# A change to a kernel

A Trainium2 kernel in raw Bass. Each change is traced through the code before it is run; then its result is given, and at the end why.

## The inputs

From the reference program:

~~~python
kernel_name = 'mk_recurrent_d2_jaxref_r8_0a98ec'
~~~

The reference program's inputs, by name, type and shape:

~~~text
L0_attn_x: float32 [4, 512, 256]
L0_attn_wq: float32 [256, 2048]
L0_attn_wk: float32 [256, 512]
L0_attn_wv: float32 [256, 64]
L0_attn_wo: float32 [256, 256]
L0_ffn_w_gate_up: float32 [2048, 256]
L0_ffn_w_proj: float32 [256, 1024]
L1_attn_Wq: float32 [256, 256]
L1_attn_bq: float32 [256]
L1_attn_Wk: float32 [256, 256]
L1_attn_bk: float32 [256]
L1_attn_Wv: float32 [256, 256]
L1_attn_bv: float32 [256]
L1_attn_Wo: float32 [256, 256]
L1_attn_bo: float32 [256]
L1_ffn_W0: float32 [1024, 256]
L1_ffn_bias0: float32 [1024]
L1_ffn_W1: float32 [256, 1024]
L1_ffn_bias1: float32 [256]
~~~

## The kernel

This version passes the check below. Parts that the changes do not touch are left out, as marked.

~~~python
import numpy as np
import concourse.bass as bass
from concourse import mybir
from contextlib import ExitStack
F32 = mybir.dt.float32
F32R = mybir.dt.float32r
BF16 = mybir.dt.bfloat16
F16 = mybir.dt.float16
ALU = mybir.AluOpType
ACT = mybir.ActivationFunctionType
AX = mybir.AxisListType
P = 128
B, SEQ, DIM = 4, 512, 256
TT = SEQ // P
DC = DIM // P
EPS = 1e-5
NH, NKV, DQK, DV = 16, 4, 128, 16
REP = NH // NKV
WIN, FRONT = 64, 32
SCALE0 = 1.0 / float(np.sqrt(np.float32(DQK)))
QT = 32
NT = P // QT
# ... lines 23 to 25 left out
SLOT = 32
DVE1 = DV + 1
HID = 1024
HC = HID // P
GS = 64
EPS_RMS = float(np.finfo(np.float32).eps)
HD = 16
# ... lines 33 to 44 stand in the diff
    def __init__(self, sem, per):
        self.sem, self.per = sem, per
    def at(self, b, count):
        return b * self.per + count
def misc_jobs(b):
    jobs = []
    for s in range(NKV * TT):
# ... lines 52 to 59 stand in the diff
    order = [(0, name) for name in front + [("v0",)]]
    for b in range(B):
        following = [(b + 1, name) for name in front] if b + 1 < B else []
# ... lines 63 to 69 stand in the diff
        if name[0] in PLACED:
            bank[b, name] = PLACED[name[0]][name[-1] % len(PLACED[name[0]])]
# ... lines 72 to 74 left out
    before, last = {}, {}
    for job in order:
# ... lines 77 to 82 stand in the diff
def ffn_at(b, s):
    per_unit = FFN_LATER if b else FFN_FIRST
    n = sum(per_unit[:s])
# ... lines 86 to 91 left out
def build(nc, A, out):
    ctx = ExitStack()
    with ctx:
        def sb(name, shape, dt=F32):
            return ctx.enter_context(nc.sbuf_tensor(name, shape, dt))
        def sem(name):
            return ctx.enter_context(nc.semaphore(name))
        def sig(name, per):
            return Signal(sem(name), per)
# ... lines 101 to 104 left out
        wpT = sb("wpT", [P, HC, DIM])
        w1q_sb = sb("w1q_sb", [P, DC, DIM])
        w1k_sb = sb("w1k_sb", [P, DC, DIM])
        w1v_sb = sb("w1v_sb", [P, DC, DIM])
# ... lines 109 to 115 stand in the diff
        b1_bc = sb("b1_bc", [P, DIM])
        cos_sb = sb("cos_sb", [P, SEQ])
        sin_sb = sb("sin_sb", [P, SEQ])
# ... lines 119 to 124 left out
        X = sb("X", [P, 2, TT, DIM])
        xnT = sb("xnT", [P, DC, SEQ])
        xnT_hi = sb("xnT_hi", [P, DC, SEQ], F32R)
        xnT_lo = sb("xnT_lo", [P, DC, SEQ], F32R)
# ... lines 129 to 132 left out
        H = sb("H", [P, HC, SEQ])
        th = sb("th", [P, 2, SEQ])
        H16 = H[:, :, :].bitcast(F16)
        V0 = sb("V0", [P, TT, NKV * DVE1])
        VW = sb("VW", [P, NWIN, NKV * DVE1])
# ... lines 138 to 147 stand in the diff
        KT_AT, Q_AT, SW_AT, KW_AT, SM_AT, PT_AT = 0, 1024, 5120, 6144, 7680, 8704
# ... lines 149 to 151 left out
        def cut(at, *dims):
            n = int(np.prod(dims))
            names = "abcd"[:len(dims)]
            v = region[:, at:at + n]
            if len(dims) == 1:
                return v
            return v.rearrange(f"p ({' '.join(names)}) -> p {' '.join(names)}",
                               **{c: d for c, d in zip(names, dims)})
# ... lines 160 to 168 left out
        sq = cut(SQ_AT, 2, SEQ)
        F = cut(SQ_AT, TT, DIM)
        TE0 = cut(KT_AT, TT, DIM)
        P1 = cut(0, 8, SEQ)
        Tn = cut(4096, 2, HD, GH * (S16 // 2))
        Y = cut(7680, 2, SEQ)
# ... lines 175 to 182 stand in the diff
        PG = PIECE // GS
        TERN_ORDER = [0, 4, 2, 1, 5, 3]
        x_slot1 = X[:, 1, :, :].rearrange("p t d -> p (t d)")
# ... lines 186 to 193 left out
        small = H[:, HC - 1, :]
        tsum = [small[:, 0 + 40 * i:0 + 40 * i + PG] for i in range(NPIECE)]
        tthr = [small[:, 16 + 40 * i:16 + 40 * i + PG] for i in range(NPIECE)]
        tscl = [small[:, 32 + 40 * i:32 + 40 * i + PG // 2].bitcast(BF16) for i in range(NPIECE)]
# ... lines 198 to 204 stand in the diff
        at = {job: n for n, job in enumerate(order)}
# ... lines 206 to 211 stand in the diff
            k = (n - WIDE_FROM) % 6
            return t_ring[k] if k < 3 else s_ring[(4 * NH - 6 + k) % 3]
        misc_full = sem("misc_full")
        L0S, L1S = NKV * TT, 4 * NH
        s_full = sig("s_full", L0S + L1S)
        L0T = NKV * TT
        t_full = sig("t_full", L0T + L1S)
# ... lines 219 to 226 stand in the diff
        tables_loaded = sem("tables_loaded")
# ... lines 228 to 231 left out
        const_set = sem("const_set")
# ... lines 233 to 238 left out
        xnT_ready = sig("xnT_ready", 2 * DC)
# ... lines 240 to 261 left out
        sg_step = sig("sg_step", 2 * TT)
# ... lines 263 to 277 stand in the diff
        wt_full, wt_freed = sem("wt_full"), sem("wt_freed")
# ... lines 279 to 281 left out
        tern_step = [sem("tern_dve"), sem("tern_pool")]
# ... lines 283 to 289 stand in the diff
                "xt": lambda: [(xlo_ready, n + 1)],
                "xh": lambda: [(xnT_ready, DC + n + 1)],
# ... lines 292 to 294 left out
                "gate": lambda: [(gate_done, n + 1)],
# ... lines 296 to 305 stand in the diff
        def misc(b, name):
            return misc_bank[bank_of[b, name]]
        def misc_take(pe, b, name):
            if before[b, name]:
                b0, earlier = before[b, name]
                for signal, count in released(earlier):
                    pe.wait_ge(signal.sem, signal.at(b0, count))
        def misc_done(ins, name):
            ins.then_inc(misc_full, 1)
        def misc_wait(eng, b, name):
            eng.wait_ge(misc_full, at[b, name] + 1)
# ... lines 317 to 323 left out
        TURN_UNITS = (3, 6)
# ... lines 325 to 332 left out
        def _(sp):
            def load_x(b):
                if b == 1:
                    sp.wait_ge(f_part, 2 * N_F)
                if b >= 2:
                    sp.wait_ge(out_stored[b % 2].sem, out_stored[b % 2].at(b // 2, 0))
                sp.dma_start(X[:, b % 2], A["x"][b].rearrange("(t p) d -> p t d", p=P))\
                    .then_inc(x_loaded[b % 2].sem, 16)
            def load_wrope(b, r):
                if r >= 5:
                    sp.wait_ge(cos_done.sem, cos_done.at(b, r - 4))
                elif b:
# ... lines 345 to 381 stand in the diff
            def load_windows(b):
                sp.wait_ge(v0_stored.sem, v0_stored.at(b, 16))
                for k in range(SPAN // QT):
                    src = v_rows[WIN + k * QT:WIN + k * QT + NWIN * QT].rearrange("(n p) d -> p n d", p=QT)
                    sp.dma_start(VW[k * QT:(k + 1) * QT, :, :], src).then_inc(vw_loaded.sem, 16)
                front = v_rows[0:FRONT].unsqueeze(1).broadcast_to([FRONT, NWIN, NKV * DVE1])
                sp.dma_start(VW[SPAN:P, :, :], front).then_inc(vw_loaded.sem, 16)
            def store(b, t):
                sp.wait_ge(x2_ready.sem, x2_ready.at(b, t + 1))
                sp.dma_start(out[b, t * P:(t + 1) * P, :], X[:, b % 2, t, :])\
                    .then_inc(out_stored[b % 2].sem, 16)
            def load_piece(n):
                i, rows = TERN_ORDER[n], PIECE // DIM
                if n >= 4:
                    sp.wait_ge(tern_act, 3 * (0 if n == 4 else 2) + 1)
# ... lines 397 to 402 left out
            def load_ffn1(n):
                if n == 0:
                    sp.wait_ge(tern_act, 3 * 4 + 1)
                else:
                    sp.wait_ge(f_part, 2 * n)
# ... lines 408 to 422 left out
            for b in range(B):
# ... lines 424 to 439 left out
                if b + 1 < B:
# ... lines 441 to 450 stand in the diff
                store(B - 1, t)
            for k in range(2):
                sp.wait_ge(out_stored[k].sem, out_stored[k].at(B // 2, 0))
        @block.gpsimd
        def _(pool):
            def chunks(ap):
                return ap.rearrange("(c p) n -> p c n", p=P)
            def rotate(b, r):
                g, i = r // 5, r % 5
                dst = rotated(g, i)
# ... lines 461 to 504 left out
            for b in range(B):
# ... lines 506 to 509 left out
                if b == 0:
                    for dst, src in ((w1q_sb, "w1q"), (w1k_sb, "w1k"), (w1v_sb, "w1v")):
                        pool.dma_start(dst[:, :, :], chunks(A[src])).then_inc(w1_loaded, 16)
# ... lines 513 to 529 left out
        def _(act):
            act.dma_start(ident[:, :], A["ident"]).then_inc(ident_loaded, 16)
            for dst, src in ((cos_sb, "cos"), (sin_sb, "sin")):
# ... lines 533 to 539 stand in the diff
            act.dma_start(wo0_sb[:, :, :], A["wo0"].rearrange("(c p) n -> p c n", p=P)).then_inc(w_loaded, 16)
            def prepare(n):
                i = TERN_ORDER[n]
                own = i >= NGU
                act.wait_ge(tern_loaded[i], 16)
                if turn(i):
                    act.wait_ge(tern_ready[own], turn(i))
                nc.scalar.activation(tern_w[own], tern_raw[i], ACT.Copy).then_inc(tern_act, 1)
                act.wait_ge(tern_act, 3 * n + 1)
                nc.scalar.activation(tern_a[own], tern_w[own], ACT.Abs).then_inc(tern_act, 1)
                nc.scalar.activation(tern_s[own], tern_w[own], ACT.Sign).then_inc(tern_act, 1)
            prepare(0)
            prepare(1)
            def turned_weights(k):
# ... lines 554 to 556 left out
                if n < 8:
                    dst = wguT[:, n % 2, (n // 2) * 512:(n // 2) * 512 + 512]
# ... lines 559 to 562 left out
                nc.scalar.activation(dst, src, ACT.Copy).then_inc(wt_freed, 1)
# ... lines 564 to 593 left out
            def key_windows(b, g):
                act.wait_ge(rope_done.sem, rope_done.at(b, 5 * g + 1))
                if g:
                    act.wait_ge(s_full.sem, s_full.at(b, TT * g))
                keys = kT[:, g % 2, :]
                for k in range(SPAN // QT):
                    src = keys[:, WIN + k * QT:WIN + k * QT + NWIN * QT].rearrange("p (n j) -> p n j", j=QT)
                    nc.scalar.activation(kW[:, :, k * QT:(k + 1) * QT], src, ACT.Copy).then_inc(kw_ready.sem, 1)
                front = keys[:, 0:FRONT].unsqueeze(1).broadcast_to([P, NWIN, FRONT])
                nc.scalar.activation(kW[:, :, SPAN:P], front, ACT.Copy).then_inc(kw_ready.sem, 1)
            def exps(b, u):
                for i in range(NT):
                    act.wait_ge(mx0_done.sem, mx0_done.at(b, NT * u + i + 1))
                    nc.scalar.activation(Sm[:, u % 2, i, :], Sm[:, u % 2, i, :], ACT.Exp,
                                         bias=nb0[:, u % 2, i:i + 1], scale=-1.0)\
                        .then_inc(p0_ready.sem, 1)
            def turned_outputs(b, c):
                misc_wait(act, b, ("ot", c))
                nc.scalar.activation(OT0[:, c, :], misc(b, ("ot", c))[:, :], ACT.Copy).then_inc(ot_ready.sem, 1)
            def half_tanh(b, i):
                misc_wait(act, b, ("gate", i))
                if b or i >= 2:
# ... lines 616 to 630 stand in the diff
                    swap(b, r)
            front(0)
            for b in range(B):
                if b == 0:
                    prepare(2)
                    act.wait_ge(w_loaded, 16 * N_W)
                    nc.scalar.activation(bo_bc[:, :], bo_bc[:, :], ACT.Copy, scale=0.5).then_inc(bo_halved, 1)
# ... lines 638 to 659 left out
                for t in range(TT):
                    act.wait_ge(f_ready.sem, f_ready.at(b, t + 1))
                    nc.scalar.activation(TE0[:, t, :], F[:, t, :], ACT.Tanh, scale=0.5)\
# ... lines 663 to 698 stand in the diff
        def _(pe):
            pe.wait_ge(ident_loaded, 16)
            def turn_weights(k):
# ... lines 702 to 709 left out
                dst = misc(*order[turn_job(k)])[:, 0:256].bitcast(BF16)
                for j in range(4):
                    if n < 8:
                        row = (n // 2) * 4 + j
                        src = tern_q[:, row * DIM + (n % 2) * P:row * DIM + (n % 2) * P + P]
                    else:
                        at_ = 2 * HID * DIM // P + (j % 2) * HID + (2 * (n - 8) + j // 2) * P
                        src = tern_q[:, at_:at_ + P]
                    mm = nc.tensor.transpose(dst[:, j * P:(j + 1) * P], src, identb[:, :])
                mm.then_inc(wt_full, 1)
# ... lines 720 to 807 left out
            def token_rows(b, name, lhs, rhs, n):
                misc_take(pe, b, name)
                for c in range(n):
                    mm = nc.tensor.matmul(misc(b, name)[:, 0:DIM], lhs(c), rhs(c),
# ... lines 812 to 818 left out
            pe.wait_ge(tables_loaded, 16 * N_TAB)
            values0(0)
            for b in range(B):
                def ffn_job(kind, i):
                    name, col = (kind, i), (kind == "up") * HID + i * P
                    misc_take(pe, b, name)
                    for n, (part, c) in enumerate((part, c) for part in (xnT_hi, xnT_lo) for c in range(DC)):
                        mm = nc.tensor.matmul(misc(b, name)[:, :], wguT[:, c, col:col + P], part[:, c, :],
                                              start=(n == 0), stop=(n == 2 * DC - 1))
# ... lines 828 to 834 stand in the diff
                    for c in range(HC):
                        mm = nc.tensor.matmul(misc(b, ("proj", t))[:, 0:DIM], H[:, c, t * P:(t + 1) * P],
                                              wpT[:, c, :], start=(c == 0), stop=(c == HC - 1))
                    return mm
                for s in range(NKV * TT + 2):
                    if s == NKV * TT:
                        pe.wait_ge(h_ready.sem, h_ready.at(b, HC))
                        projected(0)
                    if s < NKV * TT:
# ... lines 844 to 848 left out
                        if b == 0 and s in TURN_UNITS:
                            first = 6 * TURN_UNITS.index(s)
                            for k in range(6):
                                turn_weights(first + k)
                            pe.wait_ge(wt_freed, first + 6)
# ... lines 854 to 890 left out
                        mm = nc.tensor.matmul(misc(b, ("qk", j))[:, cols], w[:, c, (j // 2) * P:(j // 2 + 1) * P],
                                              xnT[:, c, cols], start=(c == 0), stop=(c == DC - 1))
                    if h == 1:
                        misc_done(mm, ("qk", j))
                def values1(j):
                    misc_take(pe, b, ("v1", j))
                    for t in range(2):
                        tok = (2 * j + t) * P
                        for c in range(DC):
                            mm = nc.tensor.matmul(misc(b, ("v1", j))[:, t * DIM:(t + 1) * DIM],
# ... lines 901 to 904 left out
                pe.wait_ge(xnT_ready.sem, xnT_ready.at(b, DC + 1))
# ... lines 906 to 909 left out
                pe.wait_ge(xnT_ready.sem, xnT_ready.at(b, DC + 2))
# ... lines 911 to 914 left out
                def up1_job(i):
                    name = ("dup", i)
                    misc_take(pe, b, name)
                    for n, (k, c) in enumerate((k, c) for k in range(3) for c in range(DC)):
                        mm = nc.tensor.matmul(misc(b, name)[:, :], w0T[:, k, c, i * P:(i + 1) * P],
# ... lines 920 to 968 stand in the diff
                        pe.wait_ge(o_step.sem, o_step.at(b, 3 * (NKV + g - 1) + 1))
                    for h in range(GH):
                        n = 4 * GH * g + GH * k + h
                        mm = nc.tensor.matmul(o_bank[h * SLOT:h * SLOT + DVE1, :], V1[:, k, GH * g + h, :],
# ... lines 973 to 1012 stand in the diff
                if b + 1 < B:
                    front(b + 1)
                pe.wait_ge(y_ready.sem, y_ready.at(b, 2))
                for t in range(TT):
                    rows = slice(t * P, (t + 1) * P)
                    token_rows(b, ("wo1", t), lambda c: Y[:, c, rows], lambda c: wo1_sb[:, c, :], 2)
                if b + 1 < B:
# ... lines 1020 to 1029 stand in the diff
            nc.vector.memset(V1[:, :, :, HD:DVE1], 1.0).then_inc(const_set, 1)
            nc.vector.memset(o_bank[:, :], 0.0).then_inc(const_set, 1)
            def scales(i):
                n = TERN_ORDER.index(i)
# ... lines 1034 to 1041 left out
            def quantise(i):
# ... lines 1043 to 1051 left out
                nc.vector.tensor_tensor(q, w, a, ALU.add).then_inc(tern_ready[0], 1)
# ... lines 1053 to 1172 left out
            def gate_of(b, layer, t, f):
                TE = (TE0, TE1)[layer]
                dve.wait_ge(te_ready.sem, te_ready.at(b, layer * TT + t + 1))
                nc.vector.scalar_tensor_tensor(out=TE[:, t, :], in0=TE[:, t, :], scalar=1.0, in1=f,
                                               op0=ALU.add, op1=ALU.mult).then_inc(g_ready.sem, 1)
# ... lines 1178 to 1191 left out
            for b in range(B):
# ... lines 1193 to 1220 left out
                def gated_attention(t):
                    misc_wait(dve, b, ("wo0", t))
# ... lines 1223 to 1239 left out
                def half_rows(h):
                    cols = slice(h * 256, (h + 1) * 256)
                    dve.wait_ge(xnT_ready.sem, xnT_ready.at(b, DC + h + 1))
                    nc.vector.tensor_copy(x16[:, :, cols], xnT[:, :, cols]).then_inc(x16_ready.sem, 1)
                def values1(j):
                    misc_wait(dve, b, ("v1", j))
                    src = misc(b, ("v1", j))[:, :].rearrange("p (t h d) -> p t h d", t=2, d=HD)
                    bias = bv_bc[:, :].rearrange("p (h d) -> p h d", d=HD).unsqueeze(1)\
# ... lines 1248 to 1286 stand in the diff
                                            ALU.add).then_inc(e_ready.sem, 1)
                for m in range(4 * NH):
                    maximum(m)
                    g, i = m // (4 * GH), m % (4 * GH)
                    if i == 15:
# ... lines 1292 to 1308 stand in the diff
                    nc.vector.transpose(Y[:, k, :], Tn[:, k, :, :].rearrange("p d c -> p (d c)"))\
                        .then_inc(y_ready.sem, 1)
                dve.wait_ge(g_ready.sem, g_ready.at(b, 2 * TT))
                def gated_output(t):
                    misc_wait(dve, b, ("wo1", t))
# ... lines 1314 to 1336 left out
    first = ((j <= i) & (j > i - WIN)) | ((j < FRONT) & (j <= i - WIN))
    first = np.tile(first.reshape(NT, 1, QT, P), (1, REP, 1, 1)).reshape(NT, P, P).transpose(1, 0, 2)
# ... lines 1339 to 1346 left out
def kernel(L0_attn_x, L0_attn_wq, L0_attn_wk, L0_attn_wv, L0_attn_wo, L0_ffn_w_gate_up, L0_ffn_w_proj,
# ... lines 1348 to 1352 left out
    def halves(w):
        return np.asarray(w).reshape(DIM, -1, DQK // 2, 2).transpose(1, 0, 3, 2).reshape(-1, DIM, DQK)
    rope_weights = np.concatenate([halves(L0_attn_wk)[:, None],
                                   halves(L0_attn_wq).reshape(NKV, REP, DIM, DQK)], axis=1)
    rope_weights = rope_weights.reshape(5 * NKV, DIM, DQK)
# ... lines 1358 to 1371 stand in the diff
    }
    nc = bacc.Bacc("TRN2", target_bir_lowering=False, num_devices=1)
    arrays, A = {}, {}
    for name, a in data.items():
        a = np.ascontiguousarray(a)
# ... lines 1377 to 1382 left out
~~~

## The check

Each version is built for the chip and then run in the instruction-level simulator with its race detector on. The run must end, and the outputs must be finite and agree with the reference within bounds. A version can fail by a data race, a semaphore race, a deadlock, NaN or inf, wrong values, a read of memory that it has not written, or a refusal by the build. The simulator fills memory that was never written with NaN and refuses most reads of bytes that still belong to an earlier tile.

## Change 1, to the kernel above

~~~diff
--- before.py
+++ after.py
@@ -33,12 +33,14 @@
 GH = 4
 NG = NH // GH
 SCALE1 = 1.0 / float(np.sqrt(HD))
-HALF = 4 * HD
-NPAIR = NH // 2
+ROWS = 2 * HD
 LEAD = 4 * GH + 12
 WIDE_FROM = 4 * NH - LEAD
-N_SPILL, N_DEAL = 6, 8
-UP_FIRST, DOWN_FROM, DOWN_STEP = 6, 3, 9
+QUADS = LEAD // GH
+UP_PER_QUAD = (1, 1, 1, 1, 1, 1, 2)
+MT_QUAD = 5
+DOWN_STEPS = {0: (0, 12), 1: (0, 12), **{q: (1, 4) for q in range(3, 9)}, **{q: (2, 4) for q in range(11, 17)},
+              **{q: (3, 8) for q in range(20, 26, 2)}}
 RSQRT = 13
 S16 = SEQ // 32
 class Signal:
@@ -52,8 +54,8 @@
         jobs += [("rope", r) for r in rope_at(s)] + ffn_at(b, s) + ([("ot", 0)] if s == OT_UNIT else [])
     jobs += [("proj", 0), ("proj", 1), ("ot", 1), ("wo0", 0), ("wo0", 1), ("proj", 2), ("proj", 3), ("wo0", 2), ("wo0", 3)]
     jobs += [("xh", 0), ("v1", 0), ("xh", 1)] + [("qk", j) for j in range(4)] + [("v1", 1)]
-    jobs += [("dup", i) for i in range(HC)] + [("down", 0), ("down", 1), ("mt", 0), ("down", 2), ("down", 3)]
-    jobs += [("mt", g) for g in range(1, NG)]
+    jobs += [("dup", i) for i in range(MT_QUAD + 1)] + [("mt", 0)] + [("dup", i) for i in range(MT_QUAD + 1, HC)]
+    jobs += [("down", 0)] + [(kind, t) for t in range(1, TT) for kind in ("mt", "down")]
     return jobs
 def misc_order():
     front = [("xt", 0, c) for c in range(DC)] + [("rope", r) for r in range(5)]
@@ -63,7 +65,7 @@
         order += [(b, name) for name in misc_jobs(b)] + following + [(b, ("wo1", t)) for t in range(TT)]
         order += [(b + 1, ("v0",))] if b + 1 < B else []
     return order
-PLACED = {"xh": (0,), "qk": (1, 2, 3, 4), "v1": (5, 6), "dup": (1, 2, 3, 4), "down": (3, 4, 1, 2), "mt": (2,)}
+PLACED = {"xh": (0,), "qk": (1, 2, 3, 4), "v1": (5, 6), "dup": (3, 4), "down": (2,), "mt": (2,)}
 def misc_banks(order):
     bank, turn = {}, 0
     for b, name in order:
@@ -77,6 +79,8 @@
         before[job] = last.get(bank[job])
         last[bank[job]] = job
     return bank, before
+TANHS = (7, 21, 37, 54)
+FFN_ROWS, GATES = (33, 47, 62), (38, 53)
 OT_UNIT = NKV * TT - 1
 FFN_FIRST = [0, 0, 0, 2, 0, 1, 1, 2, 0, 1, 1, 2, 2, 2, 2, 0]
 FFN_LATER = [0, 0, 2, 2, 0, 0, 2, 2, 0, 0, 2, 2, 2, 1, 1, 0]
@@ -109,7 +113,8 @@
         wo1_sb = sb("wo1_sb", [P, 2, DIM])
         w0T = sb("w0T", [P, 3, DC, HID], BF16)
         w1T = sb("w1T", [P, 3, HC, DIM], BF16)
-        bqk_sb = sb("bqk_sb", [P, 4])
+        bqk_sb = sb("bqk_sb", [P, 8])
+        own_rows = sb("own_rows", [P, 2])
         b0_sb = sb("b0_sb", [P, HC])
         bv_bc = sb("bv_bc", [P, DIM])
         bo_bc = sb("bo_bc", [P, DIM])
@@ -138,10 +143,8 @@
         V1 = sb("V1", [P, TT, NH, DVE1])
         o_turned = sb("o_turned", [P, SEQ])
         rden = sb("rden", [P, S16])
-        Qp = sb("Qp", [P, NPAIR, SEQ], F32R)
-        Kp = sb("Kp", [P, NPAIR, SEQ], F32R)
-        mones = sb("mones", [P, P], F32R)
-        mrow = (xnT_hi, xnT_lo)
+        Qp = sb("Qp", [P, NG, SEQ])
+        Kp = sb("Kp", [P, NG, SEQ])
         mx1 = sb("mx1", [P, 2, 4 * GH])
         nm1 = sb("nm1", [P, 2, 4 * GH])
         nb0 = sb("nb0", [P, 2, REP])
@@ -175,8 +178,7 @@
         x16 = cut(6144, SEQ).bitcast(F16).rearrange("p (c n) -> p c n", c=DC)
         TE1 = cut(10752, TT, DIM)
         e16 = F.bitcast(F16)
-        mr = cut(6656, 2, P)[0:4 * GH].bitcast(F32R)
-        stage = [cut(at_, 2, 2, SEQ).bitcast(F32R) for at_ in (7680, 0)]
+        mr = cut(6656, P)[0:4 * GH]
         WCOL = 2 * HID * DIM // P + DIM * HID // P
         PIECE = 1024
         NGU, NPIECE = 2 * HID * DIM // P // PIECE, WCOL // PIECE
@@ -198,7 +200,6 @@
         fraw = x_slot1
         N_F = 4
         v_rows = nc.dram_tensor("v_rows", (SEQ, NKV * DVE1), F32, kind="Internal").ap()
-        scratch = nc.dram_tensor("scratch", (2, 2, 2, 3, HD, GH, SEQ), F32, kind="Internal").ap()
         bank = [ctx.enter_context(nc.psum_tensor(f"bank{i}", [P, 512], F32)) for i in range(8)]
         s_bank, t_bank, o_bank, m_bank = bank[0:2], bank[2:4], bank[4], bank[5:8]
         order = misc_order()
@@ -206,6 +207,12 @@
         bank_of, before = misc_banks(order)
         misc_bank = m_bank + t_bank + s_bank
         s_ring, t_ring = s_bank + m_bank[0:1], t_bank + m_bank[1:2]
+        s_quad = s_bank + m_bank[0:2]
+        def scores_bank(m):
+            return s_quad[m % 4] if m < LEAD else s_ring[(m - LEAD) % 3]
+        def scores_tile(m):
+            g, p, par = m // (4 * GH), m % (4 * GH) // 2, m % 2
+            return g, 2 * (1 - p % 2) + par, p // 2
         def turned_bank(n):
             if n < WIDE_FROM:
                 return t_ring[n % 3]
@@ -219,8 +226,6 @@
         o_full = sig("o_full", NKV + NG)
         x_loaded = [sig(f"x_loaded{k}", 16) for k in range(2)]
         wrope_loaded = [sig(f"wrope_loaded{k}", 16 * NKV) for k in range(5)]
-        spilled = [sig(f"spilled{j}", N_SPILL * 16) for j in range(2)]
-        dealt = [sig(f"dealt{g}", N_DEAL * 16) for g in range(NG)]
         m_loaded = [sig(f"m_loaded{k}", 2 * 64) for k in range(2)]
         out_stored = [sig(f"out_stored{k}", 16 * TT) for k in range(2)]
         ident_loaded = sem("ident_loaded")
@@ -263,15 +268,14 @@
         bias_part = sig("bias_part", TT)
         biased = sig("biased", TT)
         bo_halved = sem("bo_halved")
-        hi_ready = sig("hi_ready", 4)
-        lo_ready = sig("lo_ready", 4)
+        q_ready = sig("q_ready", NG)
+        k_ready = sig("k_ready", NG)
         x16_ready = sig("x16_ready", DC)
         v1_ready = sig("v1_ready", 2)
         gelu_done = sig("gelu_done", HC)
         mx1_done = sig("mx1_done", 4 * NH)
         nm1_ready = sig("nm1_ready", NG)
-        mrhi_ready = sig("mrhi_ready", NG)
-        mrlo_ready = sig("mrlo_ready", NG)
+        mr_ready = sig("mr_ready", NG)
         p1_ready = sig("p1_ready", 4 * NH)
         e_ready = sig("e_ready", TT)
         y_ready = sig("y_ready", 2)
@@ -283,7 +287,7 @@
         tern_ready = [sem("tern_gu"), sem("tern_p")]
         f_part = sem("f_part")
         f_part_act = sem("f_part_act")
-        N_TAB, N_W, N_W1 = 3, 9, 4
+        N_TAB, N_W, N_W1 = 3, 10, 4
         def released(name):
             kind, n = name[0], name[-1]
             return {
@@ -296,10 +300,10 @@
                 "up": lambda: [(h_ready, n + 1)],
                 "proj": lambda: [(f_ready, n + 1)],
                 "wo0": lambda: [(sg_step, n + 1)],
-                "qk": lambda: [(lo_ready, n + 1)],
+                "qk": lambda: [((q_ready, k_ready)[n % 2], 2 * (n // 2) + 2)],
                 "v1": lambda: [(v1_ready, n + 1)],
                 "dup": lambda: [(gelu_done, n + 1)],
-                "mt": lambda: [(mrlo_ready, n + 1)],
+                "mt": lambda: [(mr_ready, n + 1)],
                 "down": lambda: [(e_ready, n + 1)],
                 "wo1": lambda: [(sg_step, TT + n + 1)],
             }[kind]()
@@ -345,37 +349,12 @@
                     sp.wait_ge(cos_done.sem, cos_done.at(b - 1, 5 * NKV + r - 4))
                 sp.dma_start(wrope[:, r % 5], A["wrope"][r].rearrange("(c p) n -> p c n", p=P))\
                     .then_inc(wrope_loaded[r % 5].sem, 16)
-            def spill(b, half):
-                for which in range(2):
-                    j = 2 * half + which
-                    sp.wait_ge(hi_ready.sem, hi_ready.at(b, j + 1))
-                    sp.wait_ge(lo_ready.sem, lo_ready.at(b, j + 1))
-                    for par in range(2):
-                        src = stage[half][par * HALF:(par + 1) * HALF, which].bitcast(F32)
-                        sp.dma_start(scratch[half, which, par, 0:2].rearrange("k d r s -> (d r) k s"), src)                            .then_inc(spilled[half].sem, 16)
-                        if which:
-                            sp.dma_start(scratch[half, 1, par, 2].rearrange("d r s -> (d r) s"), src[:, 0, :])                                .then_inc(spilled[half].sem, 16)
-            def deal(b, g):
-                half, r0 = g // 2, (g % 2) * 2
-                if r0 == 0:
-                    sp.wait_ge(spilled[half].sem, spilled[half].at(b, N_SPILL * 16))
-                for par in range(2):
-                    for dup in range(2):
-                        rows = slice(par * HALF + dup * 2 * HD, par * HALF + (dup + 1) * 2 * HD)
-                        for dst, which, first in ((Qp, 0, 0), (Kp, 1, dup)):
-                            src = scratch[half, which, par, first:first + 2, :, r0:r0 + 2, :]
-                            sp.dma_start(dst[rows, 2 * g:2 * g + 2, :].bitcast(F32),
-                                         src.rearrange("k d r s -> (k d) (r s)")).then_inc(dealt[g].sem, 16)
             def max_rows(b, g):
-                if g >= 2:
-                    sp.wait_ge(t_full.sem, t_full.at(b, L0T + 4 * GH * (g - 1)))
-                for part, done in enumerate((mrhi_ready, mrlo_ready)):
-                    sp.wait_ge(done.sem, done.at(b, g + 1))
-                    for par in range(2):
-                        row = par * HALF + part
-                        sp.dma_start(mrow[g % 2][row:row + 1, :, :].bitcast(F32)
-                                     .rearrange("o h (t c) -> o (h t) c", c=P),
-                                     mr[par * 8:par * 8 + 8, part, :].bitcast(F32)).then_inc(m_loaded[g % 2].sem, 16)
+                sp.wait_ge(mr_ready.sem, mr_ready.at(b, g + 1))
+                for h in range(GH):
+                    row = h * ROWS + HD * (1 - g % 2)
+                    sp.dma_start(Qp[row:row + 1, g, :].rearrange("o (t c) -> o t c", c=P),
+                                 mr[h * TT:(h + 1) * TT, :]).then_inc(m_loaded[g % 2].sem, 16)
             def store_values(b):
                 sp.wait_ge(v0_ready.sem, v0_ready.at(b, 1))
                 sp.dma_start(v_rows.rearrange("(t p) n -> p t n", p=P), V0[:, :, :]).then_inc(v0_stored.sem, 16)
@@ -441,10 +420,6 @@
                     load_x(b + 1)
                     for r in range(5):
                         load_wrope(b + 1, r)
-                for half in range(2):
-                    spill(b, half)
-                    deal(b, 2 * half)
-                    deal(b, 2 * half + 1)
                 for g in range(NG):
                     max_rows(b, g)
             for t in range(TT):
@@ -533,7 +508,7 @@
                 act.dma_start(dst[:, :], A[src]).then_inc(tables_loaded, 16)
             act.dma_start(wv_sb[:, :, :], A["wv"].rearrange("(c p) n -> p c n", p=P)).then_inc(tables_loaded, 16)
             for dst, src in ((mask_first, "mask_first"), (mask_rest, "mask_rest"), (identb, "identb"),
-                             (bqk_sb, "bqk"), (b0_sb, "b0")):
+                             (bqk_sb, "bqk"), (own_rows, "own_rows"), (b0_sb, "b0")):
                 act.dma_start(dst[:, :], A[src]).then_inc(w_loaded, 16)
             for dst, src in ((bv_bc, "bv"), (bo_bc, "bo"), (b1_bc, "b1")):
                 act.dma_start(dst[:, :], A[src].partition_broadcast(P)).then_inc(w_loaded, 16)
@@ -616,15 +591,14 @@
                     act.wait_ge(h_ready.sem, h_ready.at(b, max(i - 1, 0)))
                 nc.scalar.activation(th[:, i % 2, :], misc(b, ("gate", i))[:, :], ACT.Tanh, scale=0.5)\
                     .then_inc(th_ready.sem, 1)
-            def high_part(b, j):
-                misc_wait(act, b, ("qk", j))
-                src = misc(b, ("qk", j))[:, :]
-                dst = stage[j // 2][:, j % 2, 0, :]
-                if j % 2 == 0:
-                    src = src.rearrange("p (q s) -> p q s", s=S16)
-                    dst = dst.rearrange("p (s q) -> p q s", s=S16)
-                nc.scalar.activation(dst, src, ACT.Identity, bias=bqk_sb[:, j:j + 1])\
-                    .then_inc(hi_ready.sem, 1)
+            def queries(b, half):
+                misc_wait(act, b, ("qk", 2 * half))
+                src = misc(b, ("qk", 2 * half))[:, :].rearrange("p (q s) -> p q s", s=S16)
+                for odd in range(2):
+                    g = 2 * half + odd
+                    nc.scalar.activation(Qp[:, g, :].rearrange("p (s q) -> p q s", s=S16), src, ACT.Identity,
+                                         bias=bqk_sb[:, g:g + 1], scale=own_rows[:, odd:odd + 1])\
+                        .then_inc(q_ready.sem, 1)
             def front(b):
                 xnT_copies(b)
                 for r in range(5):
@@ -663,36 +637,33 @@
                         .then_inc(te_ready.sem, 1)
                 for h in range(2):
                     xnT_half(b, h)
-                for j in range(4):
-                    high_part(b, j)
+                for half in range(2):
+                    queries(b, half)
+                def max_rows(g):
+                    misc_wait(act, b, ("mt", g))
+                    nc.scalar.activation(mr[:, :], misc(b, ("mt", g))[0:4 * GH, 0:P], ACT.Copy)\
+                        .then_inc(mr_ready.sem, 1)
                 for i in range(HC):
                     misc_wait(act, b, ("dup", i))
                     nc.scalar.activation(H16[:, i, 0:SEQ], misc(b, ("dup", i))[:, :], ACT.Gelu,
                                          bias=b0_sb[:, i:i + 1]).then_inc(gelu_done.sem, 1)
-                def max_high(g):
-                    misc_wait(act, b, ("mt", g))
-                    nc.scalar.activation(mr[:, 0, :], misc(b, ("mt", g))[0:4 * GH, 0:P], ACT.Copy)\
-                        .then_inc(mrhi_ready.sem, 1)
+                    if i == MT_QUAD:
+                        max_rows(0)
                 def half_tanh1(t):
                     act.wait_ge(e_ready.sem, e_ready.at(b, t + 1))
                     nc.scalar.activation(TE1[:, t, :], e16[:, t, 0:DIM], ACT.Tanh, scale=0.5)\
                         .then_inc(te_ready.sem, 1)
                 nc.scalar.activation(warm[:, :], ones1[:, :], ACT.Exp)
-                half_tanh1(0)
-                max_high(0)
-                for t in range(1, TT - 1):
-                    half_tanh1(t)
-                act.wait_ge(spilled[1].sem, spilled[1].at(b, N_SPILL * 16))
                 for g in range(NG):
                     for i in range(4 * GH):
                         n = 4 * GH * g + i
                         act.wait_ge(t_full.sem, t_full.at(b, L0T + n + 1))
                         nc.scalar.activation(P1[:, n % 8, :], turned_bank(n)[:, :], ACT.Exp, scale=SCALE1)\
                             .then_inc(p1_ready.sem, 1)
-                        if n == 3:
-                            half_tanh1(TT - 1)
                         if i == 5 and g + 1 < NG:
-                            max_high(g + 1)
+                            max_rows(g + 1)
+                        if n in TANHS:
+                            half_tanh1(TANHS.index(n))
                 if b + 1 < B:
                     front(b + 1)
         @block.tensor
@@ -828,7 +799,7 @@
                     misc_done(mm, name)
                 if b == 0:
                     pe.wait_ge(w_loaded, 16 * N_W)
-                    pe.wait_ge(const_set, 7)
+                    pe.wait_ge(const_set, 4)
                 pe.wait_ge(xlo_ready.sem, xlo_ready.at(b, DC))
                 def projected(t):
                     misc_take(pe, b, ("proj", t))
@@ -920,49 +891,41 @@
                                               x16[:, c, :], start=(n == 0), stop=(n == 3 * DC - 1))
                     misc_done(mm, name)
                 def scores1(m):
-                    g, i = m // (4 * GH), m % (4 * GH)
-                    hp, t, par = i // 8, i // 2 % 4, i % 2
-                    if m >= 3:
+                    g, h, t = scores_tile(m)
+                    if m >= LEAD + 3:
                         pe.wait_ge(mx1_done.sem, mx1_done.at(b, m - 2))
-                    elif m == 2:
-                        pe.wait_ge(xnT_ready.sem, xnT_ready.at(b, 2 * DC))
+                    elif m >= 4:
+                        pe.wait_ge(mx1_done.sem, mx1_done.at(b, m - 3))
+                    elif m >= 2:
+                        pe.wait_ge(q_ready.sem, q_ready.at(b, 2))
                     else:
                         pe.wait_ge(v1_ready.sem, v1_ready.at(b, m + 1))
-                    rows = slice(par * HALF, (par + 1) * HALF)
-                    nc.tensor.matmul(s_ring[m % 3][:, :], Qp[rows, 2 * g + hp, t * P:(t + 1) * P],
-                                     Kp[rows, 2 * g + hp, :], start=True, stop=True)\
-                        .then_inc(s_full.sem, 1)
-                def scores_ahead(m):
                     if m % (4 * GH) == 0:
-                        g = m // (4 * GH)
-                        pe.wait_ge(dealt[g].sem, dealt[g].at(b, N_DEAL * 16))
-                    scores1(m)
-                    scores1(m + 1)
+                        pe.wait_ge(q_ready.sem, q_ready.at(b, g + 1))
+                        pe.wait_ge(k_ready.sem, k_ready.at(b, g + 1))
+                    rows = slice(h * ROWS, (h + 1) * ROWS)
+                    nc.tensor.matmul(scores_bank(m)[:, :], Qp[rows, g, t * P:(t + 1) * P], Kp[rows, g, :],
+                                     start=True, stop=True).then_inc(s_full.sem, 1)
                 def turn_max(g):
                     pe.wait_ge(nm1_ready.sem, nm1_ready.at(b, g + 1))
                     misc_take(pe, b, ("mt", g))
                     misc_done(nc.tensor.transpose(misc(b, ("mt", g))[0:4 * GH, 0:P], nm1[:, g % 2, :],
                                                   ident[:, :]), ("mt", g))
-                def scores_turned(g, k, hp):
-                    keys = slice(k * P, (k + 1) * P)
-                    for par in range(2):
-                        n = 4 * GH * g + GH * k + 2 * hp + par
-                        if n >= WIDE_FROM + 6:
-                            pe.wait_ge(p1_ready.sem, p1_ready.at(b, n - 5))
-                        elif n >= WIDE_FROM + 3:
-                            pe.wait_ge(mx1_done.sem, mx1_done.at(b, 4 * NH - 5 + n - WIDE_FROM))
-                        elif n >= 3:
-                            pe.wait_ge(p1_ready.sem, p1_ready.at(b, n - 2))
-                        else:
-                            pe.wait_ge(e_ready.sem, e_ready.at(b, n + 1))
-                        rows = slice(par * HALF, (par + 1) * HALF)
-                        nc.tensor.matmul(turned_bank(n)[:, :], Kp[rows, 2 * g + hp, keys], Qp[rows, 2 * g + hp, :],
-                                         start=True, stop=False)
-                    for par in range(2):
-                        n = 4 * GH * g + GH * k + 2 * hp + par
-                        rows = slice(par * HALF, (par + 1) * HALF)
-                        nc.tensor.matmul(turned_bank(n)[:, :], mones[rows, :], mrow[g % 2][rows, hp, :],
-                                         start=False, stop=True).then_inc(t_full.sem, 1)
+                def scores_turned(n):
+                    g, k, h = n // (4 * GH), n // GH % TT, n % GH
+                    if n >= WIDE_FROM + 6:
+                        pe.wait_ge(p1_ready.sem, p1_ready.at(b, n - 5))
+                    elif n >= WIDE_FROM + 3:
+                        pe.wait_ge(mx1_done.sem, mx1_done.at(b, 4 * NH - 5 + n - WIDE_FROM))
+                    elif n >= 3:
+                        pe.wait_ge(p1_ready.sem, p1_ready.at(b, n - 2))
+                    elif n == 2:
+                        pe.wait_ge(mx1_done.sem, mx1_done.at(b, LEAD))
+                    else:
+                        pe.wait_ge(gelu_done.sem, gelu_done.at(b, HC - 1 + n))
+                    rows = slice(h * ROWS, (h + 1) * ROWS)
+                    nc.tensor.matmul(turned_bank(n)[:, :], Kp[rows, g, k * P:(k + 1) * P], Qp[rows, g, :],
+                                     start=True, stop=True).then_inc(t_full.sem, 1)
                 def attend1(g, k):
                     pe.wait_ge(p1_ready.sem, p1_ready.at(b, 4 * GH * g + GH * (k + 1)))
                     if k == 0:
@@ -973,40 +936,51 @@
                                               P1[:, n % 8, :], start=(k == 0), stop=(k == TT - 1))
                     if k == TT - 1:
                         mm.then_inc(o_full.sem, 1)
-                def down(first, last):
-                    for m in range(first, min(last, TT * 3 * HC)):
-                        t, n = m // (3 * HC), m % (3 * HC)
-                        name = ("down", t)
-                        if n == 0:
-                            misc_take(pe, b, name)
+                def down(t, first, last):
+                    name = ("down", t)
+                    if first == 0:
+                        misc_take(pe, b, name)
+                    for n in range(first, last):
                         mm = nc.tensor.matmul(misc(b, name)[:, 0:DIM], H16[:, n % HC, t * P:(t + 1) * P],
                                               w1T[:, n // HC, n % HC, :],
                                               start=(n == 0), stop=(n == 3 * HC - 1))
-                        if n == 3 * HC - 1:
-                            misc_done(mm, name)
-                for i in range(UP_FIRST):
-                    up1_job(i)
-                for m in range(0, LEAD, 2):
-                    if m == 4 * GH + 2:
+                    if last == 3 * HC:
+                        misc_done(mm, name)
+                ups = iter(range(HC))
+                for quad in range(QUADS):
+                    for h in range(GH):
+                        scores1(GH * quad + h)
+                    for _ in range(UP_PER_QUAD[quad]):
+                        up1_job(next(ups))
+                    if quad == MT_QUAD:
                         turn_max(0)
-                    scores_ahead(m)
-                    if UP_FIRST + m // 2 < HC:
-                        up1_job(UP_FIRST + m // 2)
-                    if m // 2 == DOWN_FROM:
-                        pe.wait_ge(gelu_done.sem, gelu_done.at(b, HC))
-                    n = DOWN_STEP * (m // 2 - DOWN_FROM)
-                    down(max(n, 0), n + DOWN_STEP)
-                pe.wait_ge(v1_ready.sem, v1_ready.at(b, 2))
+                def down_part(q):
+                    if q in DOWN_STEPS:
+                        t, count = DOWN_STEPS[q]
+                        first = sum(c for p, (j, c) in DOWN_STEPS.items() if j == t and p < q)
+                        if q == 0:
+                            pe.wait_ge(gelu_done.sem, gelu_done.at(b, HC))
+                        down(t, first, first + count)
                 for g in range(NG):
                     pe.wait_ge(m_loaded[g % 2].sem, m_loaded[g % 2].at(b, 64 * (g // 2) + 64))
                     for k in range(TT):
-                        for hp in range(2):
-                            n = 4 * GH * g + GH * k + 2 * hp
-                            scores_turned(g, k, hp)
-                            if n + LEAD < 4 * NH:
-                                scores_ahead(n + LEAD)
-                            if (k, hp) == (1, 0) and g + 1 < NG:
+                        n = 4 * GH * g + GH * k
+                        q = n // 2
+                        if n >= WIDE_FROM:
+                            for h in range(GH):
+                                scores_turned(n + h)
+                            if k == 1 and g + 1 < NG:
                                 turn_max(g + 1)
+                            down_part(q)
+                        else:
+                            for hp in range(2):
+                                for m in (n + 2 * hp, n + 2 * hp + 1):
+                                    scores_turned(m)
+                                for m in (n + 2 * hp, n + 2 * hp + 1):
+                                    scores1(m + LEAD)
+                                if (k, hp) == (1, 0):
+                                    turn_max(g + 1)
+                                down_part(q + hp)
                         if k or g:
                             attend1(g if k else g - 1, (k - 1) % TT)
                 attend1(NG - 1, TT - 1)
@@ -1020,10 +994,6 @@
                     values0(b + 1)
         @block.vector
         def _(dve):
-            nc.vector.memset(mones[:, :].bitcast(F32), 0.0).then_inc(const_set, 1)
-            dve.wait_ge(const_set, 1)
-            for par in range(2):
-                nc.vector.memset(mones[par * HALF:par * HALF + 2, :].bitcast(F32), 1.0).then_inc(const_set, 1)
             nc.vector.memset(ones1[:, :], 1.0).then_inc(const_set, 1)
             nc.vector.memset(V0[:, :, :].rearrange("p t (g d) -> p t g d", d=DVE1)[:, :, :, DV:DVE1], 1.0)\
                 .then_inc(const_set, 1)
@@ -1248,39 +1218,29 @@
                         .broadcast_to([P, 2, NH, HD])
                     nc.vector.tensor_tensor(V1[:, 2 * j:2 * j + 2, :, 0:HD], src, bias, ALU.add)\
                         .then_inc(v1_ready.sem, 1)
-                def low_part(j):
-                    misc_wait(dve, b, ("qk", j))
-                    dve.wait_ge(hi_ready.sem, hi_ready.at(b, j + 1))
-                    src, (hi, lo) = misc(b, ("qk", j))[:, :], (stage[j // 2][:, j % 2, part, :] for part in range(2))
-                    if j % 2 == 0:
-                        src = src.rearrange("p (q s) -> p q s", s=S16)
-                        hi = hi.rearrange("p (s q) -> p q s", s=S16)
-                        lo = lo.rearrange("p (s q) -> p q s", s=S16)
-                    nc.vector.scalar_tensor_tensor(out=lo, in0=src, scalar=bqk_sb[:, j:j + 1], in1=hi,
-                                                   op0=ALU.add, op1=ALU.subtract)\
-                        .then_inc(lo_ready.sem, 1)
+                def keys(half):
+                    misc_wait(dve, b, ("qk", 2 * half + 1))
+                    for odd in range(2):
+                        g = 2 * half + odd
+                        nc.vector.tensor_scalar(Kp[:, g, :], misc(b, ("qk", 2 * half + 1))[:, :],
+                                                own_rows[:, odd:odd + 1], bqk_sb[:, NG + g:NG + g + 1],
+                                                ALU.mult, ALU.add).then_inc(k_ready.sem, 1)
                 half_rows(0)
                 values1(0)
                 half_rows(1)
-                for j in range(4):
-                    low_part(j)
+                for half in range(2):
+                    keys(half)
                 values1(1)
-                FFN_ROWS, GATES = (12, 17, 22, 27), (16, 21, 26, 35)
                 def maximum(m):
-                    g, i = m // (4 * GH), m % (4 * GH)
-                    column = i % 2 * 8 + i // 2
+                    g, h, t = scores_tile(m)
+                    column = h * TT + t
                     dve.wait_ge(s_full.sem, s_full.at(b, L0S + m + 1))
-                    nc.vector.tensor_reduce(mx1[:, g % 2, column:column + 1], s_ring[m % 3][:, :], AX.X, ALU.max)\
+                    nc.vector.tensor_reduce(mx1[:, g % 2, column:column + 1], scores_bank(m)[:, :], AX.X, ALU.max)\
                         .then_inc(mx1_done.sem, 1)
                 def negate_max(g):
                     dve.wait_ge(mx1_done.sem, mx1_done.at(b, 4 * GH * (g + 1)))
                     nc.vector.tensor_scalar(nm1[:, g % 2, :], mx1[:, g % 2, :], -1.0, None, ALU.mult)\
                         .then_inc(nm1_ready.sem, 1)
-                def max_low(g):
-                    misc_wait(dve, b, ("mt", g))
-                    dve.wait_ge(mrhi_ready.sem, mrhi_ready.at(b, g + 1))
-                    nc.vector.tensor_tensor(mr[:, 1, :], misc(b, ("mt", g))[0:4 * GH, 0:P], mr[:, 0, :],
-                                            ALU.subtract).then_inc(mrlo_ready.sem, 1)
                 def ffn_rows(t):
                     misc_wait(dve, b, ("down", t))
                     nc.vector.tensor_tensor(e16[:, t, 0:DIM], misc(b, ("down", t))[:, 0:DIM], b1_bc[:, :],
@@ -1292,17 +1252,17 @@
                         negate_max(g)
                     if i == 15 and g >= 2:
                         outputs1(b, g - 2)
-                    if i == 2 and g:
-                        max_low(g - 1)
                     if m in FFN_ROWS:
                         ffn_rows(FFN_ROWS.index(m))
                     if m in GATES:
                         t = GATES.index(m)
                         gate_of(b, 1, t, e16[:, t, 0:DIM])
-                max_low(NG - 1)
+                gate_of(b, 1, 2, e16[:, 2, 0:DIM])
                 if b + 1 < B:
                     first_norm(b + 1)
+                ffn_rows(3)
                 outputs1(b, NG - 2)
+                gate_of(b, 1, 3, e16[:, 3, 0:DIM])
                 outputs1(b, NG - 1)
                 dve.wait_ge(o_step.sem, o_step.at(b, 3 * (NKV + NG)))
                 for k in range(2):
@@ -1358,14 +1318,20 @@
     wo1 = np.asarray(L1_attn_Wo).reshape(2, S16 // 2, NG, GH, DIM).transpose(0, 3, 2, 1, 4)
     def dealt(v):
         v = np.asarray(v)
-        return np.moveaxis(v.reshape(*v.shape[:-1], 2, GH, 2, HD), -3, -1).reshape(v.shape)
-    bq, bk = (dealt(v).reshape(2, P) for v in (L1_attn_bq, L1_attn_bk))
+        return np.swapaxes(v.reshape(*v.shape[:-1], 2, 2, GH, HD), -3, -2).reshape(v.shape)
+    def placed(v, row):
+        rows = np.full((2, 2, GH, 2, HD), 0, np.float32)
+        for odd in range(2):
+            rows[:, odd, :, odd] = dealt(v).reshape(2, GH, 2, HD)[:, :, odd]
+            rows[:, odd, :, 1 - odd, 0] = row
+        return rows.reshape(NG, P)
+    own = np.stack([np.arange(P) // HD % 2 == odd for odd in range(2)], axis=1).astype(np.float32)
     data = {
         "x": L0_attn_x, "wrope": rope_weights, "wv": L0_attn_wv,
         "wo0": L0_attn_wo, "wgu": L0_ffn_w_gate_up, "wp": L0_ffn_w_proj,
         "w1q": dealt(L1_attn_Wq), "w1k": dealt(L1_attn_Wk), "w1v": L1_attn_Wv, "wo1": wo1.reshape(DIM, DIM),
         "w0T": np.asarray(L1_ffn_W0).T, "w1T": np.asarray(L1_ffn_W1).T,
-        "bqk": np.stack([bq[0], bk[0], bq[1], bk[1]], axis=1),
+        "bqk": np.concatenate([placed(L1_attn_bq, 0), placed(L1_attn_bk, 1)]).T, "own_rows": own,
         "b0": np.asarray(L1_ffn_bias0).reshape(HC, P).T,
         "bv": L1_attn_bv, "bo": L1_attn_bo, "b1": L1_ffn_bias1,
         "identb": np.eye(P, dtype=ml_dtypes.bfloat16), **constants(),
~~~

### Trace

1. The hunks in order.
 - Constants: `ROWS`=32, `LEAD`=28, `WIDE_FROM`=36, `QUADS`=7, `DOWN_STEPS`.
 - Job list and `PLACED`: `dup` on misc 3,4 (bank2, bank3); `down` and `mt` on misc 2 (bank7).
 - `TANHS`, `FFN_ROWS`, `GATES`: new trip points.
 - Buffers: `bqk_sb` [P,8], new `own_rows`, `Qp`/`Kp` become F32 [P,4,512]; `mones`, `mrow`, `stage` and `scratch` go; `mr` is one plane.
 - Banks: `s_quad`, `scores_bank`, `scores_tile` are added.
 - Semaphores: `spilled`, `dealt`, hi/lo go; `q_ready`, `k_ready`, `mr_ready` come; `N_W`=10; release table.
 - SP: spill and deal removed, `max_rows` rewritten. ACT: `queries`, `max_rows`, tanh points. PE: scores, turned scores, `down`. DVE: memsets, `keys`, `maximum`, tail. Host: `dealt`, `placed`, `own`.

2. Start-up counts. The `w_loaded` DMAs are wo0 (1), the list of six with `own_rows`, and bv/bo/b1 (3), so 10 = `N_W`. `const_set` loses the three mones memsets, and ones1, V0, V1 and o_bank leave 4, which is the new wait. `own_rows` is read by ACT after its `w_loaded` wait and by DVE after a qk job of PE, which waited on `w_loaded`. These counts agree.

3. Is the data layout right? `dealt` puts head (half, odd, h) at partitions 32h+16·odd, group 2·half+odd. `queries` multiplies by `own_rows` and adds the bias, so the foreign 16 rows become 0. `keys` gives 0·src+1 in the first foreign row. `max_rows` writes Qp row 32h+16(1-g%2) with the negated maximum. Column `h*TT + t` of nm1 becomes row h·4+t of `mr`, and four rows go to t·128+c. The turned product is score minus max. Host `bqk` is 8×128 transposed, [128,8]. An ACTIVATE may take [P,1] bias and scale, and the two DVE pointer scalars are both fp32. The values agree.

4. Can the `max_rows` DMA overtake scores, or `mr` be overwritten early? The DMA follows `mr_ready`, behind mt g, behind `nm1_ready` g+1, behind 16(g+1) maxima, so scores of group g are finished. ACT rewrites `mr` for g+1 only after mt g+1, and PE issues that after waiting `m_loaded` for g: 4×16=64, matching `64 * (g // 2) + 64`. Closed by `pe.wait_ge(m_loaded[g % 2].sem, ...)`.

5. Is the misc order kept? PE issues dup 0..5, `turn_max(0)` at quad 5, dup 6,7. Down 0 runs at q=0,1 (12+12=24). mt1 comes at n=4 (q=2). Down 1 runs q=3..8, mt2 comes at q=10, down 2 runs q=11..16, mt3 comes at n=36 (q=18), down 3 runs q=20,22,24. This equals the job list.
 Deadlock? mt1 takes bank7 after `e_ready` 1, made after maximum(33). PE has issued `scores1(33)` before `turn_max(1)`, and down 0 is done. DVE needs nothing further there. mt3 needs `e_ready` 3, after maximum(62), and scores 62 and 63 are issued at n=34,35. No cycle appears.

6. First bank trips. m=0,1 use bank0, bank1, guarded by `v1_ready`. m=2 uses bank5, last used by xh, whose copies PE awaited before qk. m=3 uses bank6, last used by qk 0, freed by `q_ready` 2. m=4 waits for count 1, maximum(0), same bank0. Hence the quad ring holds at its start.

7. Middle trip, quad to ring. m=27 is bank6. m=28 is `s_ring[0]`=bank0, previous m=24, wait 25. m=29 is bank1, previous 25, wait 26. m=30 is bank5, previous 26, wait 27. m=31 is bank0, previous 28, wait `m - 2`=29. n=0 on bank2 follows dup 6 (gelu 7), n=1 on bank3 follows dup 7 (gelu 8), n=2 on bank6 follows m=27 (mx1 28). All of these close.

8. Last trip, where turned scores take over the score banks. `turned_bank` keeps `return t_ring[k] if k < 3 else s_ring[(4 * NH - 6 + k) % 3]`. For n=39, k=3: 61%3=1, bank1. n=40: 62%3=2, bank5. n=41: 63%3=0, bank0.
 The old score map was `s_ring[m % 3]`, so bank1 last held m=61, and `mx1_done` at 64-5+3=62 covered it.
 The new map is `s_ring[(m - LEAD) % 3]`: m=61 gives 33%3=0, bank0; m=62 gives 34%3=1, bank1; m=63 gives 35%3=2, bank5. Thus bank1 last holds m=62, and its reader, maximum(62), is the 63rd increment. The wait for n=39 is still for 62.

9. Does anything else order n=39 behind maximum(62)? At n=32, hp=1, PE issues turned 34,35 and then `scores1(62)`, `scores1(63)`. `scores1(63)` waits for 61. At n=36 the wide branch issues `scores_turned` 36..39 before `turn_max(3)`. n=36,37,38 wait `p1_ready` 34, 35, 36. The exps up to n=35 depend on ACT events: tanh at n=7 and 21 (e_ready 1 and 2, after m=33 and 47) and `max_rows(2)` at n=21, behind mt2 and negate of group 2's predecessors. `attend1(1, 3)` waits p1 32. None reaches m=62. `nm1_ready` 4, which would, is waited only in `turn_max(3)`, after n=39. So PE may write bank1 while DVE's `tensor_reduce` for m=62 reads it or has not begun.

10. Neighbours: n=40 waits 63 while bank5 holds m=63 (64th), but it is issued after `turn_max(3)`, so `nm1_ready` 4 closes it. n=41 on bank0, m=61, is covered. The fault is n=39 alone, in every batch.

11. Other places: P1 at 0..4096 no longer meets `stage`, so the removed `spilled` wait guarded only deleted data. Next batch's front on bank5..7 comes after `p1_ready` 64 and all maxima.

12. Weighing: build, layout, counts and slot order hold. The unordered pair is PE's write of turned score 39 to bank1 against DVE's read of score 62 there. The Trainium skill's PSUM page says a TensorE write and a VectorE read of one bank × quadrant must be semaphore-guarded. Wrong maxima could follow, but the unordered access itself should be reported first. The forecast is a data race.

Verdict before the run: it fails with a data race (chance of passing: 5 in 100).

### Result

The version failed with a data race.

~~~text
PsumBankConflict: PSUM bank conflict (core 0): PE WRITE(bank1) and the earlier DVE READ(bank1) both use PSUM bank 1, partitions 0-31, and nothing orders them: the earlier instruction is DVE instruction #431 and engine PE is only synchronized with DVE instructions through #430.
Prior Instruction I-8077 : DVE TensorReduce wait:S[s_full]>=79 out=[dt.float32@mx1_set+19:[[32, 128], [1, 1]]] in=[dt.float32@bank1_set:[[512, 128], [1, 512]]] op=AluOpType.max axis=AxisListType.X  update:S[mx1_done]++1
Current Instruction I-3927 :  PE Matmult wait:S[mx1_done]>=62 out=[dt.float32@bank1_set:[[512, 128], [1, 512]]] in=[dt.float32@Qp_set+197632:[[2048, 32], [1, 512]], dt.float32@Kp_set+197760:[[2048, 32], [1, 128]]] start_tensor_calc=True stop_tensor_calc=True tile_size=(32, 128) tile_position=(96, 0)  update:S[t_full]++1
~~~

## Trying a fix

Steps 8 and 9 found it. `S[s_full]>=79` is DVE's read of score 62 (16+62+1) on bank1; PE's `mx1_done>=62`, at tile position 96, is turned score 39. The turned-score ring lacks `LEAD`; shifting it restores all three bank-and-count pairs without changing a wait.

~~~diff
--- before.py
+++ after.py
@@ -218,5 +218,5 @@
                 return t_ring[n % 3]
             k = (n - WIDE_FROM) % 6
-            return t_ring[k] if k < 3 else s_ring[(4 * NH - 6 + k) % 3]
+            return t_ring[k] if k < 3 else s_ring[(4 * NH - 6 + k - LEAD) % 3]
         misc_full = sem("misc_full")
         L0S, L1S = NKV * TT, 4 * NH
~~~

For n=39, 40 and 41 the banks become bank0, bank1 and bank5, last read by maxima 61, 62 and 63; the waits for 62, 63 and 64 match. Reuse six later still follows `p1_ready`. The next batch now finds other final turned scores in these banks, but `attend1(NG - 1, TT - 1)` waits for all exponentials first. A second fault hidden by the early stop, in values or left-out lines, is the remaining risk; passing is likely. Chance of passing: 86 in 100.

The patched version passed the check.

The run confirms that the patched version passes; it was not run on a chip. The patch cures the fault by pairing each bank with the wait that already protects it. It adds no wait and gives up nothing the change set out to do. Raising the wait of turned score 39 by one would also mend it, at the cost of waiting for one more maximum. The tries need no correction.

## Why change 1 failed

The rule comes from the message and the Trainium skill's PSUM page: a TensorE write and a VectorE access to one bank and quadrant need a semaphore between them. Before the change, `s_ring[m % 3]` kept the score ring in step with `turned_bank`, so the unchanged wait covered the bank's last reader. If the two accesses overlap, a chip reports `PSUM_COLLISION` and the reader mostly gets wrong data, so the result on a chip could be wrong (not run).

The trace in hindsight. The forecast was right. Step 8 decided it, and step 9 ruled out other orderings. Step 9 is false in one detail: "negate of group 2's predecessors". `turn_max(2)` waits `nm1_ready` 3, so it follows `negate_max(2)` itself, after 48 maxima; this still stops short of m=62. The failing result did not test step 10's "in every batch". Step 11's bank5..7 for the next front leans partly on left-out bank rotation lines. The trace named no second fault, and the patched version passed without one showing.

To carry over. When a change shifts the phase of a PSUM bank rotation, recompute for every later user of those banks which access was last there, and check that the unchanged semaphore count, or another wait that the writer has already passed, covers that access.
